# Row-sum inversion for the attention units moved from GpSimd to the Vector engine, in quarters interleaved with the next unit's first max rows

A Trainium2 kernel in raw Bass, reviewed for correctness before it was run.

## The reference

~~~python
import numpy as np
import jax
import jax.numpy as jnp
def _softmax(x, axis=-1):
    return jax.nn.softmax(x, axis=axis)
def _gelu(x):
    return jax.nn.gelu(x, approximate=True)
def _silu(x):
    return jax.nn.silu(x)
def _sigmoid(x):
    return jax.nn.sigmoid(x)
def _layernorm(x, axis=-1, eps=1e-05):
    m = jnp.mean(x, axis=axis, keepdims=True)
    v = jnp.var(x, axis=axis, keepdims=True)
    return (x - m) / jnp.sqrt(v + eps)
def _scatter_add(tgt, idx, src, axis=0):
    return tgt.at[idx].add(src)
def _segment_sum(src, seg, n):
    return jax.ops.segment_sum(src, seg, n)
kernel_name = 'mk_xattn_ffn_d1_seqx_r2_d97cf2'
def setup_inputs(seed: int=0):
    np.random.seed(seed)
    _w = jnp.asarray
    def _rec_inputs():
        import jax
        import jax.numpy as jnp
        _rk = jax.random.key(seed)
        x = -0.0005207 + 1.001 * jax.random.normal(jax.random.fold_in(_rk, 1), (8, 1024, 512), jnp.float32)
        _lenS = 1024 - jax.random.randint(jax.random.fold_in(_rk, 7), (8,), 0, max(1, 1024 // 4) + 1, jnp.int32)
        _lenS2 = 2048 - jax.random.randint(jax.random.fold_in(_rk, 8), (8,), 0, max(1, 2048 // 4) + 1, jnp.int32)
        _ctx_1024P = jax.random.normal(jax.random.fold_in(_rk, 11), (8, 16, 512), jnp.float32)
        _ctx_1024c = jax.random.dirichlet(jax.random.fold_in(_rk, 511), 0.3 * jnp.ones((16,), jnp.float32), (8, 2048))
        _ctx_1024t = jnp.einsum('bsk,bkd->bsd', _ctx_1024c, _ctx_1024P)
        _ctx_1024t = _ctx_1024t * jax.lax.rsqrt(jnp.mean(jnp.square(_ctx_1024t)) + 1e-12) * 0.953939
        ctx_1024 = 2.81802e-05 + 1.00001 * (_ctx_1024t + 0.3 * jax.random.normal(jax.random.fold_in(_rk, 611), (8, 2048, 512), jnp.float32))
        _validS = jnp.arange(1024)[None, :] < _lenS[:, None]
        _validS2 = jnp.arange(2048)[None, :] < _lenS2[:, None]
        _causal = jnp.tril(jnp.ones((1024, 1024), dtype=bool))
        mask_BxS2_bf1 = jnp.ones((8, 2048), dtype=bool)
        return (x, ctx_1024, mask_BxS2_bf1)
    x, ctx_1024, mask_BxS2_bf1 = _rec_inputs()
    def _L0_xattn_setup():
        import jax, jax.numpy as jnp
        import numpy as np
        EMB = 512
        HEADS = 16
        HEAD_DIM = EMB // HEADS
        EPS = 1e-05
        def _layer_norm(x, gamma, beta):
            m = jnp.mean(x, axis=-1, keepdims=True)
            v = jnp.mean(jnp.square(x - m), axis=-1, keepdims=True)
            return (x - m) / jnp.sqrt(v + EPS) * gamma + beta
        key = jax.random.key(seed)
        ks = jax.random.split(key, 8)
        B, Tx, Tc = (2, 512, 4096)
        scale = 1.0 / np.sqrt(EMB)
        return {'x': jax.random.normal(ks[0], (B, Tx, EMB), dtype=jnp.float32), 'context': jax.random.normal(ks[1], (B, Tc, EMB), dtype=jnp.float32), 'context_mask': jnp.ones((B, Tc), dtype=bool), 'Wq': jax.random.normal(ks[2], (EMB, EMB), dtype=jnp.float32) * scale, 'Wk': jax.random.normal(ks[3], (EMB, EMB), dtype=jnp.float32) * scale, 'Wv': jax.random.normal(ks[4], (EMB, EMB), dtype=jnp.float32) * scale, 'Wo': jax.random.normal(ks[5], (EMB, EMB), dtype=jnp.float32) * scale, 'bo': jnp.zeros((EMB,), dtype=jnp.float32), 'g1': jnp.ones((EMB,), dtype=jnp.float32), 'b1': jnp.zeros((EMB,), dtype=jnp.float32), 'g2': jnp.ones((EMB,), dtype=jnp.float32), 'b2': jnp.zeros((EMB,), dtype=jnp.float32)}
    _L0_xattn_all = _L0_xattn_setup()
    _L0_xattn_in = {k: v for k, v in _L0_xattn_all.items() if k in ('Wq', 'Wk', 'Wv', 'Wo', 'bo', 'g1', 'b1', 'g2', 'b2')}
    del _L0_xattn_all
    def _L0_ffn_setup():
        import jax, jax.numpy as jnp
        import numpy as np
        BLOCK_SIZE = 32
        FP6_E2M3_MAX = 7.5
        def _build_fp6_e2m3_grid():
            vals = set()
            for bits in range(64):
                s = bits >> 5 & 1
                e = bits >> 3 & 3
                m = bits & 7
                v = m / 8.0 if e == 0 else (1.0 + m / 8.0) * 2.0 ** (e - 1)
                vals.add(-v if s else v)
            return np.array(sorted(vals), dtype=np.float32)
        _GRID = jnp.asarray(_build_fp6_e2m3_grid())
        def _nearest_on_grid(x, grid):
            idx = jnp.clip(jnp.searchsorted(grid, x), 0, grid.shape[0] - 1)
            idx_lo = jnp.maximum(idx - 1, 0)
            v_hi = grid[idx]
            v_lo = grid[idx_lo]
            return jnp.where(jnp.abs(x - v_lo) <= jnp.abs(x - v_hi), v_lo, v_hi)
        def _mx_quantize(t, eps=1e-30):
            rows, K = t.shape
            blocks = t.reshape(rows, K // BLOCK_SIZE, BLOCK_SIZE)
            scales = jnp.maximum(jnp.max(jnp.abs(blocks), axis=-1) / FP6_E2M3_MAX, eps)
            q = _nearest_on_grid(blocks / scales[..., None], _GRID)
            return (q, scales)
        key = jax.random.key(seed)
        k1, k2, k3 = jax.random.split(key, 3)
        x = jax.random.normal(k1, (8, 4096, 512), dtype=jnp.float32)
        weight = jax.random.normal(k2, (512, 512), dtype=jnp.float32) * 0.02
        bias = jax.random.normal(k3, (512,), dtype=jnp.float32) * 0.02
        return {'x': x, 'weight': weight, 'bias': bias}
    _L0_ffn_all = _L0_ffn_setup()
    _L0_ffn_in = {k: v for k, v in _L0_ffn_all.items() if k in ('weight', 'bias')}
    del _L0_ffn_all
    return {'x': x, 'ctx_1024': ctx_1024, 'mask_BxS2_bf1': mask_BxS2_bf1, 'L0_xattn_Wq': _L0_xattn_in['Wq'], 'L0_xattn_Wk': _L0_xattn_in['Wk'], 'L0_xattn_Wv': _L0_xattn_in['Wv'], 'L0_xattn_Wo': _L0_xattn_in['Wo'], 'L0_xattn_bo': _L0_xattn_in['bo'], 'L0_xattn_g1': _L0_xattn_in['g1'], 'L0_xattn_b1': _L0_xattn_in['b1'], 'L0_xattn_g2': _L0_xattn_in['g2'], 'L0_xattn_b2': _L0_xattn_in['b2'], 'L0_ffn_weight': _L0_ffn_in['weight'], 'L0_ffn_bias': _L0_ffn_in['bias']}
def reference(x, ctx_1024, mask_BxS2_bf1, L0_xattn_Wq, L0_xattn_Wk, L0_xattn_Wv, L0_xattn_Wo, L0_xattn_bo, L0_xattn_g1, L0_xattn_b1, L0_xattn_g2, L0_xattn_b2, L0_ffn_weight, L0_ffn_bias):
    import jax
    import jax.numpy as jnp
    def _L0_xattn_ref(x, context, context_mask, Wq, Wk, Wv, Wo, bo, g1, b1, g2, b2):
        import jax, jax.numpy as jnp
        import numpy as np
        EMB = 512
        HEADS = 16
        HEAD_DIM = EMB // HEADS
        EPS = 1e-05
        def _layer_norm(x, gamma, beta):
            m = jnp.mean(x, axis=-1, keepdims=True)
            v = jnp.mean(jnp.square(x - m), axis=-1, keepdims=True)
            return (x - m) / jnp.sqrt(v + EPS) * gamma + beta
        B, Tx, C = x.shape
        Tc = context.shape[1]
        xn = _layer_norm(x, g1, b1)
        cn = _layer_norm(context, g2, b2)
        q = (xn @ Wq.T).reshape(B, Tx, HEADS, HEAD_DIM)
        k = (cn @ Wk.T).reshape(B, Tc, HEADS, HEAD_DIM)
        v = (cn @ Wv.T).reshape(B, Tc, HEADS, HEAD_DIM)
        scores = jnp.einsum('bqhs,bkhs->bhqk', q, k) / np.sqrt(HEAD_DIM)
        scores = jnp.where(context_mask[:, None, None, :], scores, -jnp.inf)
        attn = jax.nn.softmax(scores, axis=-1)
        out = jnp.einsum('bhqk,bkhs->bqhs', attn, v).reshape(B, Tx, C)
        return out @ Wo.T + bo
    def _L0_ffn_ref(x, weight, bias):
        import jax, jax.numpy as jnp
        import numpy as np
        BLOCK_SIZE = 32
        FP6_E2M3_MAX = 7.5
        def _build_fp6_e2m3_grid():
            vals = set()
            for bits in range(64):
                s = bits >> 5 & 1
                e = bits >> 3 & 3
                m = bits & 7
                v = m / 8.0 if e == 0 else (1.0 + m / 8.0) * 2.0 ** (e - 1)
                vals.add(-v if s else v)
            return np.array(sorted(vals), dtype=np.float32)
        _GRID = jnp.asarray(_build_fp6_e2m3_grid())
        def _nearest_on_grid(x, grid):
            idx = jnp.clip(jnp.searchsorted(grid, x), 0, grid.shape[0] - 1)
            idx_lo = jnp.maximum(idx - 1, 0)
            v_hi = grid[idx]
            v_lo = grid[idx_lo]
            return jnp.where(jnp.abs(x - v_lo) <= jnp.abs(x - v_hi), v_lo, v_hi)
        def _mx_quantize(t, eps=1e-30):
            rows, K = t.shape
            blocks = t.reshape(rows, K // BLOCK_SIZE, BLOCK_SIZE)
            scales = jnp.maximum(jnp.max(jnp.abs(blocks), axis=-1) / FP6_E2M3_MAX, eps)
            q = _nearest_on_grid(blocks / scales[..., None], _GRID)
            return (q, scales)
        batch_shape = x.shape[:-1]
        in_features = x.shape[-1]
        x2 = x.astype(jnp.float32).reshape(-1, in_features)
        w2 = weight.astype(jnp.float32)
        xq, xs = _mx_quantize(x2)
        wq, ws = _mx_quantize(w2)
        xd = (xq * xs[..., None]).reshape(x2.shape)
        wd = (wq * ws[..., None]).reshape(w2.shape)
        out = xd @ wd.T + bias
        return out.reshape(*batch_shape, -1)
    x = x + _L0_xattn_ref(_layernorm(x, axis=-1), ctx_1024, mask_BxS2_bf1, L0_xattn_Wq, L0_xattn_Wk, L0_xattn_Wv, L0_xattn_Wo, L0_xattn_bo, L0_xattn_g1, L0_xattn_b1, L0_xattn_g2, L0_xattn_b2)
    x = x + _L0_ffn_ref(_layernorm(x, axis=-1), L0_ffn_weight, L0_ffn_bias)
    return x
_drawn_inputs = setup_inputs
def setup_inputs(seed=0):
    import zlib
    import numpy as np
    out = dict(_drawn_inputs(seed))
    spreads = {'L0_xattn_bo': (0.0, 0.1),
     'L0_xattn_g1': (1.0, 0.2),
     'L0_xattn_b1': (0.0, 0.452),
     'L0_xattn_g2': (1.0, 0.2),
     'L0_xattn_b2': (0.0, 0.1)}
    factors = {'L0_ffn_bias': 3.546}
    for name, (base, spread) in spreads.items():
        noise = np.random.default_rng([zlib.crc32(name.encode()), seed]).standard_normal(out[name].shape)
        drawn = base * np.exp(spread * noise) if base else spread * noise
        out[name] = jnp.asarray(drawn.astype(out[name].dtype))
    for name, factor in factors.items():
        out[name] = (out[name] * factor).astype(out[name].dtype)
    return out
~~~

## The kernel before

This version passed the check below.

~~~python
from contextlib import ExitStack, contextmanager
import concourse.bass as bass
from concourse import mybir
F32, F16, F8, U8 = mybir.dt.float32, mybir.dt.float16, mybir.dt.float8e4, mybir.dt.uint8
ALU, ACT, AX = mybir.AluOpType, mybir.ActivationFunctionType, mybir.AxisListType
P = 128
HALF = 512
EPS = 1e-5
MASK_K = MASK_Q = 60000.0
MAX_SCALE = 256.0
BLOCK = 32
FP6_MAX, SCALE_MIN = 7.5, 1e-30
FP8_STEP = 64.0
def apart(eng, mark):
    eng.sem_inc(mark, 1)
class Chain:
    def __init__(self, eng, sem, mark):
        self.eng, self.sem, self.mark, self.base, self.n = eng, sem, mark, 0, 0
    def did(self, ins):
        ins.then_inc(self.sem, 1)
        self.n += 1
    def settle(self):
        self.eng.wait_ge(self.sem, self.base + self.n)
    def settle_apart(self):
        self.settle()
        apart(self.eng, self.mark)
    @contextmanager
    def loop(self, count, per):
        with self.eng.Fori(0, count) as i:
            base, n = self.base, self.n
            self.base, self.n = base + n + i * per, 0
            yield i
            assert self.n == per, (self.n, per)
            self.base, self.n = base, n + count * per
def build(nc, x, ctx_in, mask, wqT, wkT, wvT, woT, bo, affine_in, w, wb, out):
    B, T, D = x.shape
    C = ctx_in.shape[1]
    H, HD = 16, D // 16
    CC = D // P
    G = H * HD // P
    J = P // HD
    assert (T, C, D, CC, G, J) == (1024, 2048, 512, 4, 4, 4)
    KT = C // P
    NU = 2 * G
    QT = HALF // P
    XCH, CCH = T // HALF, C // HALF
    NCH = XCH + CCH
    qk = lambda f: [("qk", f, i) for i in range(4)]
    vs = lambda f: [("v", f, i) for i in range(4)]
    FRONT = [p for f in range(NCH) for p in qk(f) + (vs(f) if XCH <= f < NCH - 2 else [])] + vs(NCH - 2) + vs(NCH - 1)
    HEAD = [(r, 0) for r in range(16)] + [(r, 1) for r in range(12, 16)]
    AFTER = {("qk", NCH - 2, i): 2 for i in range(4)} | {("qk", NCH - 1, i): 3 for i in range(4)}
    AFTER |= {p: 3 for p in FRONT[-7:-1]} | {FRONT[-1]: 2}
    NB = D // BLOCK
    SCALE = float(HD) ** -0.5
    TT = T // P
    levels = nc.dram_tensor("levels", [2, HALF], F16, kind="Internal").ap()
    mask_dram = nc.dram_tensor("mask_rows", [B, C], F16, kind="Internal").ap()
    nc.disable_value_cache = True
    with ExitStack() as es:
        sb = lambda name, shape, dt: es.enter_context(nc.sbuf_tensor(name, shape, dt))
        sem = lambda name: es.enter_context(nc.semaphore(name))
        KA = sb("keys_stacked", [P, H * C], F16)
        QA = sb("queries_stacked", [P, NU * J * HALF], F16)
        V = sb("values", [P, KT * D], F32)
        WO, WD = (sb(f"w{n}T", [P, CC, D], F32) for n in "od")
        W3 = sb("wkT_wvT_wqT", [P, 3 * CC * D], F32)
        WK, WV, WQ = (W3[:, CC * D * i:CC * D * i + CC * D].rearrange("p (c d) -> p c d", c=CC) for i in range(3))
        R = sb("region", [P, 8192], F32)
        T4 = [R[:, 2048 * i:2048 * i + 2048].rearrange("p (c t) -> p c t", c=CC) for i in range(2)]
        XB = [t.rearrange("p (n d) -> p n d", n=4) for t in (R[:, 4096:6144], V[:, 12 * D:16 * D])]
        KS = R[:, 6144:8192].bitcast(F16).rearrange("p (s g t) -> p s g t", s=2, g=G)
        PR = [R[:, 2048 * i:2048 * i + 2048] for i in range(4)]
        TS = J * HALF
        AO = QA[:, :].bitcast(F32)
        AO_UNIT = J * HALF // 2
        X1 = R[:, 0:4096].rearrange("p (i d) -> p i d", i=TT)
        XD = [V[:, D * i:D * i + D] for i in range(2)]
        XDT = [V[:, D * (2 + i):D * (3 + i)].rearrange("p (c t) -> p c t", c=CC) for i in range(2)]
        RL = sb("row_sums_inverse", [P, HALF], F32)
        Y8 = RL[:, 0:P].bitcast(F8)
        VR = [sb(f"v_tile{i}", [P, P], F32) for i in range(2)]
        bo_all, wb_all = V[:, 4 * D:5 * D], V[:, 5 * D:6 * D]
        ident = sb("ident", [P, P], F32)
        ones = sb("ones", [P, HD], F32)
        zeros = sb("zeros", [HD, P], F16)
        affine = sb("affine", [P, 4, CC], F32)
        stats = sb("stats", [P, 4, 6], F32)
        mv = sb("mean_var", [P, 4, 2], F32)
        ve = sb("var_eps", [P, 4], F32)
        rs = sb("rstd", [P, 4], F32)
        mhalf = sb("minus_half", [P, 4], F32)
        minus1 = sb("minus_one", [P, 1], F32)
        mpart = sb("max_parts", [P, 2, J * QT, 2], F32)
        nmax = sb("minus_max", [P, 2, J * QT], F32)
        mT = [sb(f"max_rows{i}", [J * QT, P], F16) for i in range(2)]
        amax, qscale, inv64, scale64 = (sb(n, [P, NB], F32) for n in ("amax", "qscale", "inv64", "scale64"))
        PS = es.enter_context(nc.psum_tensor("banks", [P, 8, HALF], F32))
        MXB = [PS[:, 0:2, :], PS[:, 2:4, :]]
        STB = [PS[:, 4, :], PS[:, 5, :]]
        OB, LB = PS[:, 6, :], PS[:, 7, :]
        PJB = [OB, LB]
        TURN = PS[0:J * QT, 4, 0:P]
        bank = lambda c: PS[:, c, :]
        s_w = sem("weights_loaded")
        s_wr = sem("projection_weights_loaded")
        s_id = sem("ident_steps")
        s_cst = sem("constants_set")
        s_msk = sem("mask_steps")
        s_mdr = sem("mask_rows_stored")
        s_mk = sem("mask_row_loaded")
        s_x = [sem(f"tokens_loaded{i}") for i in range(2)]
        s_ve = sem("variance_ready")
        s_rs = sem("rstd_ready")
        s_nx = sem("tokens_normalised")
        s_tp = sem("transposed")
        s_te = sem("transposed_copied")
        s_pj = sem("projected")
        s_k1 = sem("high_part_written")
        s_k2 = sem("low_part_written")
        s_vv = sem("values_written")
        s_kd = sem("stacked_rows_stored")
        s_mxf = sem("max_scores_made")
        s_mxd = sem("max_scores_reduced")
        s_nm = sem("maxima_ready")
        s_mt = sem("maxima_transposed")
        s_mc = sem("maxima_copied")
        s_mr = sem("maxima_row_stored")
        s_st = sem("scores_made")
        s_ex = sem("exponentials_made")
        s_pv = sem("pv_steps_done")
        s_pr = sem("exponentials_paired")
        s_cb = sem("pairs_added")
        s_on = sem("unit_outputs_copied")
        s_inv = sem("row_sums_inverted")
        s_an = sem("unit_normalised")
        s_xl = sem("residual_loaded")
        s_xb = sem("residual_biased")
        s_op = sem("out_projected")
        s_x1 = sem("x1_made")
        s_nz = sem("x1_normalised")
        s_fb = sem("x1_biased")
        s_xd = sem("quantised")
        s_tt = sem("quantised_transposed")
        s_tc = sem("quantised_copied")
        s_ff = sem("ffn_done")
        s_y = sem("y_made")
        s_out = sem("out_stored")
        s_dve = sem("vector_chain")
        s_aparts = [sem(f"mark{i}") for i in range(3)]
        blk = es.enter_context(nc.Block())
        @blk.sync
        def _(e):
            e.dma_start(R[0:B, 0:C // 4].bitcast(U8), mask).then_inc(s_w, 16)
            e.dma_start(WO[:, :, :], woT.rearrange("(c p) n -> p c n", p=P)).then_inc(s_w, 16)
            e.dma_start(affine[:, :, :], affine_in).then_inc(s_w, 16)
            e.dma_start(XB[0], w.rearrange("(n p) c -> p n c", p=P)).then_inc(s_w, 16)
            e.wait_ge(s_msk, 2)
            e.dma_start(mask_dram, R[0:B, 1024:1024 + C // 2].bitcast(F16)).then_inc(s_mdr, 16)
            e.wait_ge(s_cst, 2)
            e.dma_start(levels.rearrange("(a r) c -> a r c", a=1),
                        QA[0:1, 0:2 * HALF].rearrange("a (r c) -> a r c", r=2)).then_inc(s_mdr, 16)
            e.wait_ge(s_mdr, 32)
            e.dma_start(KA[3 * HD + 1:3 * HD + 2, :].rearrange("p (o t) -> p o t", t=HALF),
                        levels[0:1].rearrange("a (o t) -> a o t", o=1)
                        .broadcast_to([1, H * C // HALF, HALF])).then_inc(s_mk, 16)
            def projection_weights():
                for dst, src in ((WQ, wqT), (WK, wkT), (WV, wvT)):
                    e.dma_start(dst, src.rearrange("(c p) n -> p c n", p=P)).then_inc(s_wr, 16)
            projection_weights()
            e.wait_ge(s_tt, 4)
            with e.Fori(0, B) as b:
                xb = x[bass.ds(b, 1)].rearrange("a (c n p) d -> p (a c) n d", p=P, n=4)
                cb = ctx_in[bass.ds(b, 1)].rearrange("a (c n p) d -> p (a c) n d", p=P, n=4)
                def load(c):
                    e.dma_start(XB[c % 2], xb[:, c] if c < XCH else cb[:, c - XCH]).then_inc(s_x[c % 2], 16)
                def stack(c):
                    e.wait_ge(s_k2, (b * NCH + c + 1) * G)
                    parts = (0, 0, 1) if c >= XCH else (0, 1, 0)
                    for i, part in enumerate(parts):
                        for j in range(J):
                            rows = slice(HD * i, HD * i + HD)
                            k0 = (c - XCH) * HALF
                            dst = KAv[rows, :, j, k0:k0 + HALF] if c >= XCH else QAv[rows, :, c, j, :]
                            e.dma_start(dst, KS[HD * j:HD * j + HD, part, :, :]).then_inc(s_kd, 16)
                KAv = KA[:, :].rearrange("p (g j t) -> p g j t", g=G, j=J)
                QAv = QA[:, :].rearrange("p (g q j t) -> p g q j t", g=G, q=2, j=J)
                load(0)
                e.dma_start(KA[3 * HD:3 * HD + 1, :].rearrange("p (h t) -> p h t", h=H),
                            mask_dram[bass.ds(b, 1), :].rearrange("b (o t) -> b o t", o=1)
                            .broadcast_to([1, H, C])).then_inc(s_mk, 16)
                e.dma_start(QA[3 * HD:3 * HD + 1, :].rearrange("p (o t) -> p o t", t=HALF),
                            levels[1:2].rearrange("a (o t) -> a o t", o=1)
                            .broadcast_to([1, NU * J, HALF])).then_inc(s_mk, 16)
                load(1)
                for c in range(NCH):
                    if c + 2 < NCH:
                        e.wait_ge(s_tp, b * (CC * NCH) + CC * (c + 1))
                        load(c + 2)
                    stack(c)
                with e.Fori(0, NU // 2) as g:
                    for q in range(2):
                        e.wait_ge(s_mc, b * NU + 2 * g + q + 1)
                        e.dma_start(QA[3 * HD + 1:3 * HD + 2, bass.ds((2 * g + q) * J * HALF, J * HALF)]
                                    .rearrange("o (r p) -> o r p", p=P), mT[q][:, :]).then_inc(s_mr, 16)
                e.wait_ge(s_pv, b * (NU * KT) + NU * KT + 4)
                for row, src in ((bo_all, bo), (wb_all, wb)):
                    e.dma_start(row, src.rearrange("(a n) -> a n", a=1).broadcast_to([P, D])).then_inc(s_xl, 16)
                for h in range(2):
                    e.dma_start(X1[:, 4 * h:4 * h + 4, :], xb[:, h]).then_inc(s_xl, 16)
                projection_weights()
                ob = out[bass.ds(b, 1)].rearrange("a (i p) d -> p (a i) d", p=P)
                for i in range(TT):
                    e.wait_ge(s_y, b * TT + i + 1)
                    e.dma_start(ob[:, i, :], X1[:, i, :]).then_inc(s_out, 16)
                e.wait_ge(s_out, b * (16 * TT) + 16 * TT)
                apart(e, s_aparts[1])
            e.wait_ge(s_wr, (B + 1) * 48)
        @blk.gpsimd
        def _(e):
            e.memset(ident[:, :], 0.0).then_inc(s_id, 1)
            e.wait_ge(s_id, 1)
            e.affine_select(out=ident[:, :], in_=ident[:, :], compare_op=ALU.not_equal, fill=1.0, base=0,
                            pattern=[[-1, P]], channel_multiplier=1).then_inc(s_id, 1)
            e.memset(ones[:, :], 1.0).then_inc(s_pv, 4)
            e.memset(zeros[:, :], 0.0).then_inc(s_ex, 2)
            e.memset(minus1[:, :], -1.0)
            for i, (s, n) in enumerate(((s_on, 1), (s_an, 1), (s_pr, 2), (s_cb, 1))):
                e.memset(VR[i // 2][:, 64 * (i % 2):64 * (i % 2) + 64], 0.0).then_inc(s, n)
            e.memset(mhalf[:, :], -0.5).then_inc(s_mxd, 2)
            e.wait_ge(s_mxd, 2)
            e.memset(QA[0:1, 0:HALF], MAX_SCALE).then_inc(s_cst, 1)
            e.memset(QA[0:1, HALF:2 * HALF], MASK_Q).then_inc(s_cst, 1)
            e.wait_ge(s_cst, 2)
            e.wait_ge(s_w, 16 * 4)
            e.tensor_copy(R[0:B, 2048:2048 + C], R[0:B, 0:C // 4].bitcast(U8)).then_inc(s_msk, 1)
            e.wait_ge(s_msk, 1)
            e.tensor_scalar(R[0:B, 1024:1024 + C // 2].bitcast(F16), R[0:B, 2048:2048 + C], MASK_K, -MASK_K,
                            ALU.mult, ALU.add).then_inc(s_msk, 1)
            def rstd(count, n=4):
                e.wait_ge(s_ve, count)
                e.tensor_tensor(rs[:, 0:n], ve[:, 0:n], mhalf[:, 0:n], ALU.pow).then_inc(s_rs, 1)
            per = CCH + 2 * XCH + TT
            with e.Fori(0, B) as b:
                with e.Fori(0, CCH + 2 * XCH) as c:
                    rstd(b * per + c + 1)
                with e.Fori(0, G) as g:
                    for q in range(2):
                        n = e.snap(b * NU + 2 * g + q)
                        for k in range(KT // 4):
                            first = W3[:, (k % 2) * TS:(k % 2) * TS + TS]
                            e.wait_ge(s_ex, n * (KT * J) + (4 * k + 1) * J + J + 2)
                            e.wait_ge(s_pv, n * KT + 4 * k + 4)
                            e.tensor_tensor(first, PR[0], PR[1], ALU.add).then_inc(s_pr, 1)
                            if k < KT // 4 - 1:
                                e.wait_ge(s_ex, n * (KT * J) + (4 * k + 3) * J + J + 2)
                                e.wait_ge(s_cb, n * 3 + k + 1)
                                e.tensor_tensor(W3[:, 2 * TS:3 * TS], PR[2], PR[3], ALU.add).then_inc(s_pr, 1)
                        e.wait_ge(s_on, n + 2)
                        e.tensor_tensor(RL[:, :], RL[:, :], minus1[:, :].broadcast_to([P, HALF]),
                                        ALU.pow).then_inc(s_inv, 1)
                        e.wait_ge(s_inv, n + 1)
                        ao = AO[:, bass.ds((2 * g + q) * AO_UNIT, HALF)]
                        e.tensor_tensor(ao, ao, RL[:, :], ALU.mult).then_inc(s_an, 1)
                e.wait_ge(s_xl, b * 64 + 64)
                for i in range(TT + 1):
                    if i < TT:
                        e.tensor_tensor(X1[:, i, :], X1[:, i, :], bo_all, ALU.add).then_inc(s_xb, 1)
                        rstd(b * per + CCH + 2 * XCH + i + 1, 1)
                    if i > 0:
                        e.wait_ge(s_nz, b * TT + i)
                        e.tensor_tensor(X1[:, i - 1, :], X1[:, i - 1, :], wb_all, ALU.add).then_inc(s_fb, 1)
        @blk.vector
        def _(e):
            ch = Chain(e, s_dve, s_aparts[2])
            def norm_stats(tiles, n, count):
                for i, t in enumerate(tiles):
                    ch.did(e.bn_stats(stats[:, i, :], t))
                ch.settle_apart()
                for i in range(n):
                    ch.did(e.bn_aggr(mv[:, i, :], stats[:, i, :]))
                ch.settle()
                e.tensor_scalar(ve[:, 0:n], mv[:, 0:n, 1], EPS, None, ALU.add).then_inc(s_ve, 1)
                e.wait_ge(s_rs, count)
            def centre(dst, src, i):
                return e.tensor_scalar(dst, src, mv[:, i, 0:1], rs[:, i:i + 1], ALU.subtract, ALU.mult)
            def fp6(t):
                tb = t.rearrange("p (k e) -> p k e", e=BLOCK)
                yb = Y8.rearrange("p (k e) -> p k e", e=BLOCK)
                ch.did(e.tensor_reduce(amax[:, :], tb, AX.X, ALU.max, apply_absolute_value=True))
                ch.settle()
                ch.did(e.tensor_scalar(qscale[:, :], amax[:, :], 1.0 / FP6_MAX, SCALE_MIN, ALU.mult, ALU.max))
                ch.settle()
                ch.did(e.reciprocal(inv64[:, :], qscale[:, :]))
                ch.did(e.tensor_scalar(scale64[:, :], qscale[:, :], FP8_STEP, None, ALU.mult))
                ch.settle()
                ch.did(e.tensor_scalar(inv64[:, :], inv64[:, :], 1.0 / FP8_STEP, None, ALU.mult))
                ch.settle_apart()
                ch.did(e.tensor_tensor(yb, tb, inv64[:, :].rearrange("p (k o) -> p k o", o=1)
                                       .broadcast_to([P, NB, BLOCK]), ALU.mult, saturate=False))
                ch.settle_apart()
                return e.tensor_tensor(tb, yb, scale64[:, :].rearrange("p (k o) -> p k o", o=1)
                                       .broadcast_to([P, NB, BLOCK]), ALU.mult)
            e.wait_ge(s_w, 16 * 4)
            for n in range(4):
                fp6(XB[0][:, n, :]).then_inc(s_xd, 1)
            per_norm, per_tile = 8, 8
            per_batch = CCH * per_norm + XCH * (2 * per_norm + 4) + TT * per_tile
            calls = CCH + 2 * XCH + TT
            with ch.loop(B, per_batch) as b:
                def norm(c, twice):
                    tiles = [XB[c % 2][:, i, :] for i in range(4)]
                    e.wait_ge(s_x[c % 2], b * (8 * NCH) + c // 2 * 16 + 16)
                    k = 2 * min(c, XCH) + max(c - XCH, 0)
                    norm_stats(tiles, 4, b * calls + k + 1)
                    if twice:
                        for i in range(4):
                            ch.did(centre(tiles[i], tiles[i], i))
                        ch.settle()
                        norm_stats(tiles, 4, b * calls + k + 2)
                    for i in range(4):
                        last = centre(tiles[i], tiles[i], i)
                    last.then_inc(s_nx, 1)
                def low_part(f, i):
                    j = FRONT.index(("qk", f, i))
                    e.wait_ge(s_k1, b * (NCH * G) + G * f + i + 1)
                    e.tensor_tensor(KS[:, 1, i, :], PJB[j % 2], KS[:, 0, i, :], ALU.subtract).then_inc(s_k2, 1)
                NH = 2 * J * QT * NU
                def reduce_half(idx, parity, buf, r, h):
                    e.wait_ge(s_mxf, b * NH + idx + 1)
                    e.tensor_reduce(mpart[:, buf, bass.ds(r, 1), h], MXB[parity], AX.XY, ALU.max).then_inc(s_mxd, 1)
                def max_row(idx, buf, r):
                    for h in range(2):
                        reduce_half(idx + h, h, buf, r, h)
                def maxima(buf, n, reduced):
                    e.wait_ge(s_mxd, b * NH + reduced + 2)
                    e.tensor_reduce(nmax[:, buf, :], mpart[:, buf, :, :], AX.X, ALU.max, negate=True).then_inc(s_nm, 1)
                def add_pairs(m, n, k, at):
                    e.wait_ge(s_pr, m * 7 + 2 * k + 4)
                    first = W3[:, bass.ds(at, TS)]
                    e.tensor_tensor(first, first, W3[:, 2 * TS:3 * TS], ALU.add).then_inc(s_cb, 1)
                def unit(g, q, last):
                    n = 2 * g + q
                    idx = 40 + 32 * n
                    m = e.snap(b * NU + n)
                    end = last and q == 1
                    def quad(k, head, prev, at, buf):
                        for t in range(QT):
                            if head is not None:
                                max_row(idx + 8 * k + 2 * t, buf, head * QT + t)
                            if t == 1 and prev is not None:
                                add_pairs(m, n, prev, at)
                    quad(0, None if end else 0, None, None, 1 - q)
                    with e.Fori(1, KT // 4 - 1) as k:
                        quad(k, None if end else k, k - 1, (k - 1) * TS, 1 - q)
                    if not end:
                        maxima(1 - q, n + 1, idx + 24)
                    quad(KT // 4 - 1, None if last else J - 1, KT // 4 - 2, 0, q)
                norm(0, True)
                done = 0
                for p, f, i in FRONT:
                    if p == "qk":
                        if i == 0 and f + 1 < NCH:
                            norm(f + 1, f + 1 < XCH)
                        low_part(f, i)
                    for _ in range(AFTER.get((p, f, i), 0)):
                        r, u = HEAD[done % 20]
                        reduce_half(done, done % 2, u, r, done // 20)
                        done += 1
                        if done == 36:
                            maxima(0, 0, 36)
                with e.Fori(0, G - 1) as g:
                    unit(g, 0, False)
                    unit(g, 1, False)
                unit(G - 1, 0, True)
                unit(G - 1, 1, True)
                def x1_tile(i):
                    e.wait_ge(s_op, b * TT + i + 1)
                    e.wait_ge(s_xb, b * TT + i + 1)
                    e.tensor_tensor(X1[:, i, :], bank(i % 2), X1[:, i, :], ALU.add).then_inc(s_x1, 1)
                    e.wait_ge(s_x1, b * TT + i + 1)
                    norm_stats([X1[:, i, :]], 1, b * calls + CCH + 2 * XCH + i + 1)
                    if i >= 2:
                        e.wait_ge(s_tt, 4 + b * TT + i - 1)
                    centre(XD[i % 2], X1[:, i, :], 0).then_inc(s_nz, 1)
                    e.wait_ge(s_nz, b * TT + i + 1)
                    fp6(XD[i % 2]).then_inc(s_xd, 1)
                def y_tile(i):
                    e.wait_ge(s_ff, b * TT + i + 1)
                    e.wait_ge(s_fb, b * TT + i + 1)
                    e.tensor_tensor(X1[:, i, :], bank(4 + i % 2), X1[:, i, :], ALU.add).then_inc(s_y, 1)
                x1_tile(0)
                for i in range(1, TT):
                    x1_tile(i)
                    y_tile(i - 1)
                y_tile(TT - 1)
        @blk.scalar
        def _(e):
            for n in range(4):
                e.wait_ge(s_tt, n + 1)
                e.activation(WD[:, :, n * P:n * P + P], PS[:, n % 2, :].rearrange("p (c t) -> p c t", c=CC),
                             ACT.Copy).then_inc(s_tc, 1)
            with e.Fori(0, B) as b:
                def turned(c, buf, x_side):
                    for cc in range(CC):
                        e.wait_ge(s_tp, b * (CC * NCH) + CC * c + cc + 1)
                        e.activation(T4[buf][:, cc, :], bank(4 + cc % 2), ACT.Identity,
                                     bias=affine[:, 2 * x_side + 1, cc:cc + 1],
                                     scale=affine[:, 2 * x_side, cc:cc + 1]).then_inc(s_te, 1)
                def high_part(f, i, j):
                    if f > 0 and i == 0:
                        e.wait_ge(s_kd, (b * NCH + f) * (16 * 3 * J))
                    e.wait_ge(s_pj, b * len(FRONT) + j + 1)
                    e.activation(KS[:, 0, i, :], PJB[j % 2], ACT.Copy).then_inc(s_k1, 1)
                def value(f, i, j):
                    e.wait_ge(s_pj, b * len(FRONT) + j + 1)
                    e.activation(V[:, bass.ds((4 * (f - XCH) + i) * D, D)], PJB[j % 2], ACT.Copy).then_inc(s_vv, 1)
                def exps(m, g, k, u):
                    kt = 4 * k + u
                    e.wait_ge(s_pv, m * KT + kt + 1)
                    if u % 2 == 0:
                        e.wait_ge(s_pr, m * 7 + (2 * k + u // 2 + 1 if u or k else 2))
                    for j in range(J):
                        e.wait_ge(s_st, (m * KT + kt) * J + j + 1)
                        e.activation(PR[u % 4][:, j * HALF:j * HALF + HALF], STB[j % 2], ACT.Exp,
                                     scale=SCALE).then_inc(s_ex, 1)
                        if j == 1:
                            e.wait_ge(s_pv, m * KT + kt + 3)
                            e.activation(VR[u % 2][:, :], V[:, bass.ds(kt * D + g * P, P)], ACT.Copy)
                def turned_maxima(n, buf):
                    e.wait_ge(s_mt, b * NU + n + 1)
                    e.activation(mT[buf][:, :], TURN, ACT.Copy, scale=1.0 / MAX_SCALE).then_inc(s_mc, 1)
                def unit(g, q, last):
                    n = 2 * g + q
                    m = e.snap(b * NU + n)
                    end = last and q == 1
                    ng = g + q
                    with e.Fori(0, KT // 4 - 1) as k:
                        for u in range(4):
                            exps(m, g, k, u + 1)
                    exps(m, g, KT // 4 - 1, 1)
                    exps(m, g, KT // 4 - 1, 2)
                    if not end:
                        e.wait_ge(s_mr, 16 * (m + 1))
                        turned_maxima(n + 1, 1 - q)
                    exps(m, g, KT // 4 - 1, 3)
                    if not end:
                        exps(m + 1, ng, 0, 0)
                    e.wait_ge(s_pv, m * KT + KT + 4)
                    e.wait_ge(s_an, m + 1)
                    e.activation(AO[:, bass.ds(n * AO_UNIT, HALF)], OB, ACT.Copy)
                    e.activation(RL[:, :], LB, ACT.Copy).then_inc(s_on, 1)
                turned(0, 0, 1)
                for j, (p, f, i) in enumerate(FRONT):
                    if p == "qk":
                        high_part(f, i, j)
                        if i == G - 1 and f + 1 < NCH:
                            turned(f + 1, (f + 1) % 2, int(f + 1 < XCH))
                    else:
                        value(f, i, j)
                turned_maxima(0, 0)
                exps(b * NU, 0, 0, 0)
                with e.Fori(0, G - 1) as g:
                    unit(g, 0, False)
                    unit(g, 1, False)
                unit(G - 1, 0, True)
                unit(G - 1, 1, True)
                for i in range(TT):
                    e.wait_ge(s_tt, 4 + b * TT + i + 1)
                    if i >= 2:
                        e.wait_ge(s_ff, b * TT + i - 1)
                    e.activation(XDT[i % 2], bank(2 + i % 2).rearrange("p (c t) -> p c t", c=CC),
                                 ACT.Copy).then_inc(s_tc, 1)
        @blk.tensor
        def _(e):
            def turn(dst, src):
                for i in range(4):
                    mm = e.transpose(dst[:, i * P:i * P + P], src(i), ident[:, :])
                return mm
            e.wait_ge(s_id, 2)
            for n in range(4):
                e.wait_ge(s_xd, n + 1)
                if n >= 2:
                    e.wait_ge(s_tc, n - 1)
                turn(bank(n % 2), lambda c: XB[0][:, n, c * P:c * P + P]).then_inc(s_tt, 1)
            e.wait_ge(s_tc, 4)
            e.wait_ge(s_w, 16 * 4)
            with e.Fori(0, B) as b:
                def turn_chunk(c):
                    e.wait_ge(s_nx, b * NCH + c + 1)
                    for cc in range(CC):
                        k = CC * c + cc
                        if k >= 2:
                            e.wait_ge(s_te, b * (CC * NCH) + k - 1)
                        turn(bank(4 + cc % 2), lambda i: XB[c % 2][:, i, cc * P:cc * P + P]).then_inc(s_tp, 1)
                def contract(bank, lhs, rhs):
                    for cc in range(CC):
                        mm = e.matmul(bank, lhs(cc), rhs(cc), start=(cc == 0), stop=(cc == CC - 1))
                    return mm
                def front():
                    turn_chunk(0)
                    e.wait_ge(s_wr, b * 48 + 48)
                    done = 0
                    for j, (p, f, i) in enumerate(FRONT):
                        if p == "qk" and i == 0:
                            e.wait_ge(s_te, b * (CC * NCH) + CC * (f + 1))
                        if j >= 2:
                            p2, f2, i2 = FRONT[j - 2]
                            if p2 == "qk":
                                e.wait_ge(s_k2, b * (NCH * G) + G * f2 + i2 + 1)
                            else:
                                e.wait_ge(s_vv, b * KT + 4 * (f2 - XCH) + i2 + 1)
                        tok = T4[f % 2]
                        if p == "qk":
                            W = WK if f >= XCH else WQ
                            contract(PJB[j % 2], lambda cc: W[:, cc, i * P:i * P + P],
                                     lambda cc: tok[:, cc, :]).then_inc(s_pj, 1)
                        else:
                            contract(PJB[j % 2], lambda cc: tok[:, cc, i * P:i * P + P],
                                     lambda cc: WV[:, cc, :]).then_inc(s_pj, 1)
                        if p == "qk" and i == G - 1 and f + 1 < NCH:
                            turn_chunk(f + 1)
                        for _ in range(AFTER.get((p, f, i), 0)):
                            if done == 0:
                                e.wait_ge(s_kd, (b * NCH + XCH + CCH // 2) * (16 * 3 * J))
                                e.wait_ge(s_mk, b * 32 + 48)
                            if done == 20:
                                e.wait_ge(s_kd, (b * NCH + NCH) * (16 * 3 * J))
                            r, u = HEAD[done % 20]
                            max_half(b * NH + done, done % 2, (u * J + r // QT) * HALF + r % QT * P, r // QT * C,
                                     done // 20)
                            done += 1
                NH = 2 * J * QT * NU
                MXR, STR = 3 * HD + 1, 3 * HD + 2
                def max_half(count, parity, qa, ka, h):
                    e.wait_ge(s_mxd, count + 1)
                    for k in range(2):
                        mm = e.matmul(MXB[parity][:, k, :], QA[0:MXR, bass.ds(qa, P)],
                                      KA[0:MXR, bass.ds(ka + (2 * h + k) * HALF, HALF)], start=True, stop=True)
                    mm.then_inc(s_mxf, 1)
                def turn_maxima(m, buf):
                    e.wait_ge(s_nm, m + 1)
                    e.matmul(TURN, nmax[:, buf, :], ident[:, :], start=True, stop=True).then_inc(s_mt, 1)
                def scores(ex, ka, qa, u, row=None):
                    for j in range(J):
                        if row and j >= 2:
                            max_half(row[0] + j - 2, j - 2, *row[1:], j - 2)
                        e.wait_ge(s_ex, ex + u * J + j + 1)
                        e.matmul(STB[j % 2], KA[0:STR, bass.ds(ka + j * C + u * P, P)],
                                 QA[0:STR, bass.ds(qa + j * HALF, HALF)], start=True, stop=True).then_inc(s_st, 1)
                def weigh(ex, u, end, sums=(), between=None):
                    e.wait_ge(s_ex, ex + u * J + J + 2)
                    for j in range(J):
                        mm = e.matmul(OB[HD * j:HD * j + HD, :], VR[u % 2][:, HD * j:HD * j + HD],
                                      PR[u][:, j * HALF:j * HALF + HALF], start=False, stop=end, skip_group_check=True)
                    if between:
                        between()
                    for i, (src, at, wait) in enumerate(sums):
                        if wait:
                            e.wait_ge(*wait)
                        for j in range(J):
                            mm = e.matmul(LB[HD * j:HD * j + HD, :], ones[:, :], src[:, at + j * HALF:at + (j + 1) * HALF],
                                          start=False, stop=end and i == len(sums) - 1, skip_group_check=True)
                    mm.then_inc(s_pv, 1)
                def clear(m):
                    e.wait_ge(s_on, m + 1)
                    for bank in (OB, LB):
                        e.matmul(bank[:, 0:2], zeros[:, :], zeros[:, 0:2], start=True, stop=False,
                                 skip_group_check=True)
                def unit(g, q, last):
                    m = e.snap(b * NU + 2 * g + q)
                    end = last and q == 1
                    ng, nq = (g, 1) if q == 0 else (g + 1, 0)
                    K3 = KT // 4 - 1
                    clear(m)
                    for k in range(K3 + 1):
                        ex = e.snap(m * (KT * J) + k * 4 * J)
                        ka = e.snap(g * (J * C) + 4 * k * P)
                        qa = e.snap((2 * g + q) * (J * HALF))
                        cb = e.snap(m * 3 + k)
                        rows = [None] * QT
                        if not (last if k == K3 else end):
                            count = e.snap(b * NH + 2 * g * (2 * J * QT) + (40 + 2 * J * QT * q + 8 * k))
                            to, tq = (g + 1, q) if k == K3 else (ng, nq)
                            mq = e.snap((2 * to + tq) * (J * HALF) + k * HALF)
                            mk = e.snap(to * (J * C) + k * C)
                            rows = [(count + 2 * t, mq + t * P, mk) for t in range(QT)]
                        if k < K3:
                            for u in range(4):
                                scores(ex, ka, qa, u + 1, rows[u])
                                added = [(W3, (k - 1) * TS, (s_cb, cb + 1))] if u == 3 and k > 0 else []
                                weigh(ex, u, False, added)
                            continue
                        def turn_next():
                            e.wait_ge(s_ex, ex + 2 * J + 5)
                            turn_maxima(m + 1, 1 - q)
                        scores(ex, ka, qa, 1, rows[0])
                        weigh(ex, 0, False)
                        scores(ex, ka, qa, 2, rows[1])
                        weigh(ex, 1, False, (), None if end else turn_next)
                        if not end:
                            e.wait_ge(s_mc, m + 2)
                        scores(ex, ka, qa, 3, rows[2])
                        weigh(ex, 2, False, [(PR[2], 0, None), (W3, 0, (s_cb, cb + 1))])
                        if not end:
                            e.wait_ge(s_mr, 16 * (m + 2))
                            scores(ex, e.snap(ng * (J * C) - 4 * P), e.snap((2 * ng + nq) * (J * HALF)), 4, None)
                        weigh(ex, 3, True, [(PR[3], 0, None), (W3, TS, (s_pr, m * 7 + 9))])
                        if rows[3]:
                            for h in range(2):
                                max_half(rows[3][0] + h, h, *rows[3][1:], h)
                front()
                turn_maxima(b * NU, 0)
                e.wait_ge(s_mr, 16 * (b * NU) + 16)
                scores(b * (NU * KT * J), 0, 0, 0)
                with e.Fori(0, G - 1) as g:
                    unit(g, 0, False)
                    unit(g, 1, False)
                unit(G - 1, 0, True)
                unit(G - 1, 1, True)
                e.wait_ge(s_an, b * NU + NU + 1)
                for i in range(TT + 1):
                    if i < TT:
                        if i >= 2:
                            e.wait_ge(s_x1, b * TT + i - 1)
                        contract(bank(i % 2), lambda cc: AO[:, bass.ds((2 * cc + i // 4) * AO_UNIT + i % 4 * P, P)],
                                 lambda cc: WO[:, cc, :]).then_inc(s_op, 1)
                    if i > 0:
                        k = i - 1
                        e.wait_ge(s_xd, 4 + b * TT + k + 1)
                        if k >= 2:
                            e.wait_ge(s_tc, 4 + b * TT + k - 1)
                        turn(bank(2 + k % 2), lambda c: XD[k % 2][:, c * P:c * P + P]).then_inc(s_tt, 1)
                        e.wait_ge(s_tc, 4 + b * TT + k + 1)
                        if k >= 2:
                            e.wait_ge(s_y, b * TT + k - 1)
                        contract(bank(4 + k % 2), lambda cc: XDT[k % 2][:, cc, :],
                                 lambda cc: WD[:, cc, :]).then_inc(s_ff, 1)
def kernel(x, ctx_1024, mask_BxS2_bf1, L0_xattn_Wq, L0_xattn_Wk, L0_xattn_Wv, L0_xattn_Wo, L0_xattn_bo,
           L0_xattn_g1, L0_xattn_b1, L0_xattn_g2, L0_xattn_b2, L0_ffn_weight, L0_ffn_bias):
    import numpy as np
    import concourse.bacc as bacc
    from concourse.bass_utils import run_bass_kernel_spmd
    lay = np.ascontiguousarray
    ins = {
        "x": lay(x), "context": lay(ctx_1024), "mask": lay(mask_BxS2_bf1).view(np.uint8),
        "wqT": lay(np.transpose(L0_xattn_Wq)), "wkT": lay(np.transpose(L0_xattn_Wk)),
        "wvT": lay(np.transpose(L0_xattn_Wv)), "woT": lay(np.transpose(L0_xattn_Wo)), "bo": lay(L0_xattn_bo),
        "affine": lay(np.stack([np.asarray(a).reshape(-1, P).T for a in
                                (L0_xattn_g2, L0_xattn_b2, L0_xattn_g1, L0_xattn_b1)], axis=1)),
        "w": lay(L0_ffn_weight), "wb": lay(L0_ffn_bias),
    }
    nc = bacc.Bacc("TRN2", target_bir_lowering=False, num_devices=1)
    aps = [nc.dram_tensor(f"in_{k}", a.shape, mybir.dt.from_np(a.dtype), kind="ExternalInput").ap()
           for k, a in ins.items()]
    y = nc.dram_tensor("out", ins["x"].shape, F32, kind="ExternalOutput").ap()
    build(nc, *aps, y)
    r = run_bass_kernel_spmd(nc, [{f"in_{k}": a for k, a in ins.items()}], core_ids=[0])
    return r.results[0]["out"]
~~~

## The change

The change takes the inversion of the softmax row sums off GpSimd, where it was a `pow` against a constant, and gives it to the Vector engine as a `reciprocal` over four 128-column pieces of `RL`. To keep the max-score pipeline fed, the first four max rows that each unit reduces move to the end of the previous unit. One row is then reduced before each reciprocal piece, and a prologue before the unit loop supplies the rows for unit 0. GpSimd keeps the pair sums and the final multiply, and waits on `s_inv` from the Vector engine.

~~~diff
--- before.py
+++ after.py
@@ -89,9 +89,8 @@
         mv = sb("mean_var", [P, 4, 2], F32)
         ve = sb("var_eps", [P, 4], F32)
         rs = sb("rstd", [P, 4], F32)
         mhalf = sb("minus_half", [P, 4], F32)
-        minus1 = sb("minus_one", [P, 1], F32)
         mpart = sb("max_parts", [P, 2, J * QT, 2], F32)
         nmax = sb("minus_max", [P, 2, J * QT], F32)
         mT = [sb(f"max_rows{i}", [J * QT, P], F16) for i in range(2)]
         amax, qscale, inv64, scale64 = (sb(n, [P, NB], F32) for n in ("amax", "qscale", "inv64", "scale64"))
@@ -223,9 +222,8 @@
             e.affine_select(out=ident[:, :], in_=ident[:, :], compare_op=ALU.not_equal, fill=1.0, base=0,
                             pattern=[[-1, P]], channel_multiplier=1).then_inc(s_id, 1)
             e.memset(ones[:, :], 1.0).then_inc(s_pv, 4)
             e.memset(zeros[:, :], 0.0).then_inc(s_ex, 2)
-            e.memset(minus1[:, :], -1.0)
             for i, (s, n) in enumerate(((s_on, 1), (s_an, 1), (s_pr, 2), (s_cb, 1))):
                 e.memset(VR[i // 2][:, 64 * (i % 2):64 * (i % 2) + 64], 0.0).then_inc(s, n)
             e.memset(mhalf[:, :], -0.5).then_inc(s_mxd, 2)
             e.wait_ge(s_mxd, 2)
@@ -255,11 +253,8 @@
                             if k < KT // 4 - 1:
                                 e.wait_ge(s_ex, n * (KT * J) + (4 * k + 3) * J + J + 2)
                                 e.wait_ge(s_cb, n * 3 + k + 1)
                                 e.tensor_tensor(W3[:, 2 * TS:3 * TS], PR[2], PR[3], ALU.add).then_inc(s_pr, 1)
-                        e.wait_ge(s_on, n + 2)
-                        e.tensor_tensor(RL[:, :], RL[:, :], minus1[:, :].broadcast_to([P, HALF]),
-                                        ALU.pow).then_inc(s_inv, 1)
                         e.wait_ge(s_inv, n + 1)
                         ao = AO[:, bass.ds((2 * g + q) * AO_UNIT, HALF)]
                         e.tensor_tensor(ao, ao, RL[:, :], ALU.mult).then_inc(s_an, 1)
                 e.wait_ge(s_xl, b * 64 + 64)
@@ -347,16 +342,23 @@
                     def quad(k, head, prev, at, buf):
                         for t in range(QT):
                             if head is not None:
                                 max_row(idx + 8 * k + 2 * t, buf, head * QT + t)
-                            if t == 1 and prev is not None:
+                            if t == 1:
                                 add_pairs(m, n, prev, at)
-                    quad(0, None if end else 0, None, None, 1 - q)
                     with e.Fori(1, KT // 4 - 1) as k:
                         quad(k, None if end else k, k - 1, (k - 1) * TS, 1 - q)
                     if not end:
                         maxima(1 - q, n + 1, idx + 24)
                     quad(KT // 4 - 1, None if last else J - 1, KT // 4 - 2, 0, q)
+                    for t in range(QT):
+                        if not last:
+                            max_row(idx + 32 + 2 * t, q, t)
+                        if t == 0:
+                            e.wait_ge(s_on, m + 2)
+                        part = RL[:, t * P:t * P + P]
+                        inv = e.reciprocal(part, part)
+                    inv.then_inc(s_inv, 1)
                 norm(0, True)
                 done = 0
                 for p, f, i in FRONT:
                     if p == "qk":
@@ -368,8 +370,10 @@
                         reduce_half(done, done % 2, u, r, done // 20)
                         done += 1
                         if done == 36:
                             maxima(0, 0, 36)
+                for t in range(QT):
+                    max_row(40 + 2 * t, 1, t)
                 with e.Fori(0, G - 1) as g:
                     unit(g, 0, False)
                     unit(g, 1, False)
                 unit(G - 1, 0, True)
~~~

## The check

The check is the build for the chip, then a run in the instruction-level simulator with its race detector on. The run must end, and the outputs must be finite and agree with the reference within bounds. The ways it can end:

A. it passes
B. a data race: two accesses to the same memory (SBUF, PSUM or DRAM) that nothing orders, a PSUM bank conflict among them
C. a semaphore race: a wait that different increments can meet, or an increment or clear that is not ordered with a wait and can change what the wait sees
D. deadlock or hang: instructions wait on each other for ever, whether the build finds the cycle, the simulator stops, or the run times out
E. NaN or inf turns up in an output or on the way
F. wrong values: finite, but they differ from the reference by more than the check allows
G. a read of memory that was never written or still holds another tile's data, or an access out of bounds
H. the build refuses the kernel: no space, an operand or instruction that the hardware rules do not allow, or a check of the builder such as low-precision accumulation
I. the chip stops the program with an error

## The review, before the run

**Index bookkeeping: safe.** The prologue `max_row(40 + 2 * t, 1, t)` equals unit 0's old `quad(0, ...)`. At the end of unit n, `max_row(idx + 32 + 2 * t, q, t)` has unit n+1's index and buffer, since 1-(1-q) = q. `if not last` skips units 6 and 7, whose successors need none (unit 7 is `end`). The sequence of reductions is unchanged, so the `s_mxd` thresholds in `maxima` and `max_half` still hold.

**`mpart`: safe.** Buffer q was last read by `maxima(q, n, ...)` during unit n-1, well before its rows 0..3 are rewritten. The prologue writes buffer 1, not the buffer 0 that `maxima(0, 0, 36)` reads.

**`RL` and `AO` hazards: safe.**
- ScalarE writes both and increments `s_on`. The Vector engine waits `s_on, m + 2` before the first piece.
- GpSimd waits `s_inv`, which orders it behind `s_on` transitively.
- ScalarE's next overwrite waits `s_an, m + 1`.
- - In each batch, `Y8`, which aliases `RL`, is written only after PE has waited for the last `s_an`.

**`add_pairs`: safe.** Every remaining quad has a `prev`, so dropping the None test is correct.

**Numerics and shapes: safe.** A full `reciprocal` of positive sums replaces `pow(-1)`. The four pieces cover 512 columns. `minus1` has no remaining user.

**Progress across engines: the place that deserves the least trust.** Previously GpSimd inverted `RL` as soon as `s_on` arrived. Now it stops at `e.wait_ge(s_inv, n + 1)` until the Vector engine has reduced four max rows that belong to PE's next unit. Take b = 0, the end of unit 0, with PE in unit 1 (m = 1, k = 0).

1. **Vector.** At t = 3 it runs `max_row(40 + 32 + 6, 0, 3)`, which covers halves 78 and 79. The second half waits `s_mxf >= 80`. Only afterwards comes the last reciprocal, which raises `s_inv` to 1.
2. **PE.** Row 3 is handed to `scores(ex, ka, qa, 4, rows[3])`. At j = 2 it issues half 78, so `s_mxf` = 79. It then waits `s_ex >= 64 + 4*4 + 2 + 1 = 83` before the score matmul. Half 79 is issued only at j = 3, behind that wait.
3. **ScalarE.** `s_ex` starts at 2. Unit 0 gives 64, and unit 1's tiles kt = 0..3 give 16, so it stands at 82. The 83rd count is the first exponential of kt = 4. That call is `exps(m, g, 0, 4)`, with u even, so it first waits `s_pr >= 7*1 + (0 + 2 + 1) = 10`.
4. **GpSimd.** `s_pr` starts at 2 and unit 0 adds 7, giving 9. The tenth increment is unit 1's first `PR[0] + PR[1]`. In program order that sits behind unit 0's `e.wait_ge(s_inv, n + 1)`, which needs `s_inv >= 1`.

The circle closes: Vector waits for PE, PE for ScalarE, ScalarE for GpSimd, and GpSimd for Vector.

No other instruction can supply the missing counts. `s_mxf` is incremented only by `max_half`, `s_pr` after setup only by the GpSimd adds, and `s_inv` only by the new reciprocal. Each stream blocks in order at its wait. The Trainium skill's "Debugging Trainium Hangs" lists an unsatisfiable set of semaphore waits as a usual cause of a kernel-level hang.

The earlier steps do reach this point:
- - Of `s_an`, unit 0's evacuation needs only `>= 1`, which setup supplies.
- The kt = 2 exponentials of unit 1 need `s_pr >= 9`, which is met.
- The kt = 3 value copy needs `s_pv >= 22`, met by unit 1's first two `weigh` calls.
- Rows 0 to 2 finish inside `scores` for u = 1..3, so only the second half of row 3 is out of reach.

The old order had no such cycle, because GpSimd's inversion depended only on ScalarE. No unordered access or bad value is visible before the stall.

Chances: A 2%, B 1%, C 1%, D 93%, E 0.5%, F 1%, G 0.5%, H 0.5%, I 0.5%.

Forecast: D

## The result

The version deadlocked.

~~~text
DeadlockException: Deadlock detected!
simulate(): machine quiescent with 7 timeline(s) still parked — deadlock:
  core 0 I-19908: parked on SemWait { wait: SyncWait { sync_type: semaphore, id: 123, ant_name: Some("maxima_copied"), wait_mode: sem_ge_reg, wait_value: None, wait_reg: Some("SP_tmp_260") }, receive_overhead_ns: 0 }
  core 0 I-19947: parked on SemWait { wait: SyncWait { sync_type: semaphore, id: 131, ant_name: Some("row_sums_inverted"), wait_mode: sem_ge_reg, wait_value: None, wait_reg: Some("Pool_tmp_641") }, receive_overhead_ns: 8 }
  core 0 I-20530: parked on SemWait { wait: SyncWait { sync_type: semaphore, id: 128, ant_name: Some("exponentials_paired"), wait_mode: sem_ge_reg, wait_value: None, wait_reg: Some("Activation_tmp_5957") }, receive_overhead_ns: 4 }
  core 0 I-21330: parked on SemWait { wait: SyncWait { sync_type: semaphore, id: 126, ant_name: Some("exponentials_made"), wait_mode: sem_ge_reg, wait_value: None, wait_reg: Some("PE_tmp_14145") }, receive_overhead_ns: 12 }
  core 0 I-2324: parked on SemWait { wait: SyncWait { sync_type: semaphore, id: 119, ant_name: Some("max_scores_made"), wait_mode: sem_ge_reg, wait_value: None, wait_reg: Some("DVE_tmp_2321") }, receive_overhead_ns: 7 }
  core 0 I-2325: parked on DeviceAcquire { device: Engine { engine: DVE, component: WAIT_STAGE }, role: OTHER, parts: DeviceParts { mask: 65535, mode: 0 } }
  core 0 I-2327: parked on DeviceAcquire { device: Engine { engine: DVE, component: WAIT_STAGE }, role: OTHER, parts: DeviceParts { mask: 65535, mode: 0 } }
  Core 0: ACT waits for PL, PL waits for DVE, DVE waits for PE, PE waits for ACT.
  The program has branches, so an instruction said to be still to come may never run.
  Core 0: ACT is stuck at I-20530 (FusedRegOps, just before kernel.py:429): exponentials_paired (Sem128) is 9 and must be >= 10. PL I-496 (TensorTensor, kernel.py:252) adds 1 on each pass of its loop, and PL is stuck in that loop at I-19947; 13 more instructions would add to it.
  Core 0: PL is stuck at I-19947 (FusedRegOps, just before kernel.py:259): row_sums_inverted (Sem131) is 0 and must be >= 1. DVE I-2325 (Reciprocal, kernel.py:359) would add 1, but comes 1 instruction after I-2324, where DVE is stuck; 3 more instructions would add to it.
  Core 0: DVE is stuck at I-2324 (TensorReduce, kernel.py:326): max_scores_made (Sem119) is 79 and must be >= 80. PE I-8752 (Matmult, kernel.py:542) adds 1 on each pass of its loop, and PE is stuck in that loop at I-21330; 127 more instructions would add to it.
[cut]
~~~

## The repair

A later version passed the same check. Against the failing version:

~~~diff
--- before.py
+++ after.py
@@ -254,9 +254,6 @@
                                 e.wait_ge(s_ex, n * (KT * J) + (4 * k + 3) * J + J + 2)
                                 e.wait_ge(s_cb, n * 3 + k + 1)
                                 e.tensor_tensor(W3[:, 2 * TS:3 * TS], PR[2], PR[3], ALU.add).then_inc(s_pr, 1)
-                        e.wait_ge(s_inv, n + 1)
-                        ao = AO[:, bass.ds((2 * g + q) * AO_UNIT, HALF)]
-                        e.tensor_tensor(ao, ao, RL[:, :], ALU.mult).then_inc(s_an, 1)
                 e.wait_ge(s_xl, b * 64 + 64)
                 for i in range(TT + 1):
                     if i < TT:
@@ -358,6 +355,9 @@
                         part = RL[:, t * P:t * P + P]
                         inv = e.reciprocal(part, part)
                     inv.then_inc(s_inv, 1)
+                    e.wait_ge(s_inv, m + 1)
+                    ao = AO[:, bass.ds(n * AO_UNIT, HALF)]
+                    e.tensor_tensor(ao, ao, RL[:, :], ALU.mult).then_inc(s_an, 1)
                 norm(0, True)
                 done = 0
                 for p, f, i in FRONT:
~~~

## Which parts matter

Each of these was run through the same check:

- only the part of the repair at lines 257 to 259 (from `e.wait_ge(s_inv, n + 1)`) of the failing version: deadlocked, as before
- only the part of the repair at lines 361 to 361 (from `norm(0, True)`) of the failing version: deadlocked, as before

## Why

The fault is where the change puts the only increment of `s_inv` in the Vector engine's stream. It now comes after work that belongs to the next unit:

- `max_row(idx + 32 + 2 * t, q, t)` runs before each quarter of `RL` is inverted, in every unit but the last two.
- `inv.then_inc(s_inv, 1)` follows only the quarter at t = 3.
- GpSimd still holds `e.wait_ge(s_inv, n + 1)` ahead of its pair sums for that next unit.

The semaphore values in the message place the stall at the change from unit 0 to unit 1 in the first batch. Four engines are blocked, each at a wait that precedes what another of them needs.

1. **GpSimd.** Code order: unit 0's `e.wait_ge(s_inv, n + 1)`, then on the next trip unit 1's `PR[0] + PR[1]` add, which increments `s_pr`. It is stuck at the wait: `s_inv` "is 0 and must be >= 1". The holder is the Vector engine.
2. **Vector.** Code order: the second reduction of row t = 3, then the last reciprocal with its increment. It is stuck at the reduction: `s_mxf` "is 79 and must be >= 80". I-2325, the reciprocal, is one instruction later. The holder is PE.
3. **PE.** In `scores(ex, ka, qa, 4, rows[3])` the order is half 78 at j = 2, the `s_ex` wait for that score matmul, then half 79 at j = 3. Half 78 has brought `s_mxf` to 79. The wait needs 64 + 16 + 2 + 1 = 83. The holder is ScalarE.
4. **ScalarE.** It has 2 from setup, 64 from unit 0 and 16 from kt = 0..3, so `s_ex` stands at 82. Before the first exponential of kt = 4 it waits for `s_pr` >= 7 + 3 = 10. The message says `s_pr` "is 9 and must be >= 10". The holder is GpSimd, which closes the ring.

The tool prints the same ring: "ACT waits for PL, PL waits for DVE, DVE waits for PE, PE waits for ACT." The report is cut before any line on PE's values, so 83 and 82 come from the code. SP at `maxima_copied` is a bystander, because that increment lies further on in ScalarE's stalled stream.

The repair deletes GpSimd's wait and its multiply, and places both in the Vector stream after the last reciprocal. GpSimd's first add of unit 1 then waits only for `s_ex` >= 74 and `s_pv` >= 20. Both counts are reached, so `s_pr` goes to 10, ScalarE goes on, PE issues half 79, and the Vector engine finishes the inversion. This cures the cause, since the edge from GpSimd to the Vector engine is gone from the ring. `s_an` still follows the multiply, so ScalarE's wait before it overwrites `RL` keeps its meaning.

The runs of parts show that neither half is enough:

- **Deletion alone deadlocked.** By the code, `s_an` then stays at its setup value of 1. That satisfies unit 0's wait on `s_an` but never unit 1's, `s_an` >= 2. This would be another stall than the original ring, but the message of that run is not shown.
- **Vector multiply alone deadlocked.** GpSimd's wait stays in front of the adds, so the original ring is untouched.

The removal of `minus1`, the dropped `prev` test and the choice of `reciprocal` have nothing to do with the stall. Moving the whole inversion ahead of row t = 3 should also break the ring, because rows 0 to 2 do not need `s_ex` = 83. That is not run.

## On a chip

Yes, a chip would hang as well. The ring is made of semaphore waits in the streams of four engines, and the Trainium skill's "Trainium Architecture — The Big Picture" says that the engines run their own streams and synchronise only through semaphores. This rests on that page and the code; no chip run is shown.

## The review in hindsight

The review was right in letter and in cause. It did not stop at asking whether `RL` was ordered correctly, which it was. The deciding step was to follow GpSimd's wait, whose increment had moved to another engine, past its own data: "In program order that sits behind unit 0's `e.wait_ge(s_inv, n + 1)`, which needs `s_inv >= 1`." From there it counted each semaphore at one concrete place, the first rows of unit 1.

The tool confirms three of the four values: `s_inv` 0 against 1, `s_pr` 9 against 10, and `s_mxf` 79 against 80. The fourth, `s_ex` 82 against 83, is not in the printed part of the report. The review also checked that rows 0 to 2 complete, which placed the stall at the second half of row 3, and the message agrees.

There is no real flaw in it.

## What to carry to other kernels

When a step moves to another engine, list what that engine must finish before it and what the old engine still does after its wait on it. Then follow the waits all the way round with real counts at the first unit boundary; correct ordering on the buffer itself says nothing about a ring. Work for the next unit placed ahead of an increment that the current unit needs is the place to look first. When a wait is moved to cure such a ring, check that the work it guards and that work's increment, here `s_an`, move with it: here each half of the repair alone still deadlocked.
